# A change to a kernel

A Trainium2 kernel in Tile for eight cores. Each change is traced through the code before it is run; then its result is given, and at the end why.

## The inputs

From the reference program:

~~~python
kernel_name = 'mk_prb_d1_jaxref_r8_a4b6ab'
~~~

The reference program's inputs, by name, type and shape, before any split over the cores:

~~~text
L0_attn_hidden_states: bfloat16 [4, 256, 256]
L0_attn_w_qkv: bfloat16 [256, 8192]
L0_attn_w_z: bfloat16 [256, 4096]
L0_attn_w_b: bfloat16 [256, 32]
L0_attn_w_a: bfloat16 [256, 32]
L0_attn_w_out: bfloat16 [4096, 256]
L0_attn_conv_w: bfloat16 [8192, 4]
L0_attn_dt_bias: bfloat16 [32]
L0_attn_A_log: bfloat16 [32]
L0_attn_norm_weight: bfloat16 [128]
L0_ffn_router_w: bfloat16 [256, 8]
L0_ffn_w1: bfloat16 [8, 256, 1024]
L0_ffn_w2: bfloat16 [8, 512, 256]
L0_ffn_w_gate: bfloat16 [256, 1024]
L0_ffn_w_up: bfloat16 [256, 1024]
L0_ffn_w_down: bfloat16 [1024, 256]
~~~

## The kernel

This version passes the check below. Parts that the changes do not touch are left out, as marked.

~~~python
import numpy as np
import ml_dtypes
import concourse.bass as bass
import concourse.tile as tile
from concourse import mybir
A = mybir.AluOpType
AF = mybir.ActivationFunctionType
BF = mybir.dt.bfloat16
F32 = mybir.dt.float32
CORES = ("core_a", "core_b", "hbm")
def input_shard_spec():
    return {
        "L0_attn_w_z": (None, CORES),
        "L0_attn_w_b": (None, CORES),
        "L0_attn_w_a": (None, CORES),
        "L0_attn_w_out": (CORES, None),
        "L0_attn_dt_bias": (CORES,),
        "L0_attn_A_log": (CORES,),
        "L0_ffn_w1": (CORES, None, None),
        "L0_ffn_w2": (CORES, None, None),
        "L0_ffn_w_gate": (None, CORES),
        "L0_ffn_w_up": (None, CORES),
        "L0_ffn_w_down": (CORES, None),
    }
def bc(ap, axis, n):
    shape = list(ap.shape)
    shape[axis] = n
    return ap.broadcast_to(shape)
def _consts():
# ... lines 30 to 40 left out
    return np.concatenate([ident, sl, u, np.tile(neg, (1, 4)), nstr, ic, bdn], axis=1).astype(ml_dtypes.bfloat16)
def kernel(tc: tile.TileContext, ins: dict, outs: list) -> None:
    nc = tc.nc
    V, S, P, T = nc.vector, nc.scalar, nc.gpsimd, nc.tensor
# ... lines 45 to 48 left out
    cdram = nc.inline_tensor(_consts(), name="cmasks")
    low_np = (np.arange(8)[None, :] < np.arange(8)[:, None]).astype(ml_dtypes.bfloat16)
    lowdram = nc.inline_tensor(np.ascontiguousarray(low_np), name="lowmask")
    with tc.sbuf_pool(name="sb", bufs=1) as sb, tc.sbuf_pool(name="wk", bufs=2) as wk, \
            tc.psum_pool(name="pa", bufs=2) as pap, tc.psum_pool(name="pg", bufs=6) as pgp:
        def pa(dtype=F32):
            return pap.tile([128, 512 if dtype == F32 else 1024], dtype, name="pa", tag="pa")
        def pg(dtype=F32):
            return pgp.tile([128, 512 if dtype == F32 else 1024], dtype, name="pg", tag="pg")
        def evac(e, out, in_):
            (S.copy if e else V.tensor_copy)(out=out, in_=in_)
        early = []
        def expln(**kw):
            early.append(S.activation(**kw).ins)
        def silu(out, in_):
            ins_ = S.activation(out=out, in_=in_, func=AF.Silu).ins
            for e in early:
                tc.add_manual_dep(ins_, e.name, mybir.DependencyInfo(mybir.DependencyClass.NoSync, mybir.DependencyReason.DATA), reason="table order")
        def evacn(e, out, in_):
            if e:
                S.activation(out=out, in_=in_, func=AF.Copy, scale=-1.0)
            else:
                V.tensor_scalar(out=out, in0=in_, scalar1=-1.0, scalar2=None, op0=A.mult)
        kt = lambda ap: ap.rearrange("(k p) c -> p k c", p=128)
        xs = sb.tile([128, 8, 256], BF, name="xs", tag="xs")
# ... lines 74 to 76 left out
        cm = sb.tile([128, 3 * 128 + 512 + 256], BF, name="cm")
        nc.scalar.dma_start(out=cm[:], in_=cdram[:, :])
        ident, SL, U = cm[:, 0:128], cm[:, 128:256], cm[:, 256:384]
        NEG4, NSTR, IC, BDN = cm[:, 384:896], cm[:, 896:1024], cm[:, 1024:1088], cm[:, 1088:1152]
        wsm = sb.tile([128, 2, 17], BF, name="wsm")
        dtA = sb.tile([128, 2, 4], BF, name="dtA")
        P.dma_start(out=dtA[:, 0, :], in_=bc(g("attn_dt_bias")[:].rearrange("(o c) -> o c", o=1), 0, 128))
        P.dma_start(out=dtA[:, 1, :], in_=bc(g("attn_A_log")[:].rearrange("(o c) -> o c", o=1), 0, 128))
# ... lines 85 to 88 left out
        wqk = sb.tile([128, 2, 2, 256], BF, name="wqk")
        wv_ = sb.tile([128, 2, 512], BF, name="wv_")
        cw = sb.tile([128, 8, 4], BF, name="cw")
# ... lines 92 to 97 left out
        lowm = sb.tile([128, 8], BF, name="lowm")
# ... lines 99 to 101 left out
        wz = sb.tile([128, 2, 512], BF, name="wz")
        nc.sync.dma_start(out=wz[:], in_=kt(g("attn_w_z")[:, :]))
        w1 = sb.tile([128, 2, 1024], BF, name="w1")
        nc.sync.dma_start(out=w1[:], in_=g("ffn_w1")[0, :, :].rearrange("(k p) c -> p k c", p=128))
        wga, wup = sb.tile([128, 2, 128], BF, name="wga"), sb.tile([128, 2, 128], BF, name="wup")
        nc.sync.dma_start(out=wga[:], in_=kt(g("ffn_w_gate")[:, :]))
        nc.sync.dma_start(out=wup[:], in_=kt(g("ffn_w_up")[:, :]))
        w2 = sb.tile([128, 4, 256], BF, name="w2")
        nc.sync.dma_start(out=w2[:], in_=g("ffn_w2")[0, :, :].rearrange("(k p) c -> p k c", p=128))
        wdn = sb.tile([128, 256], BF, name="wdn")
        nc.sync.dma_start(out=wdn[:], in_=g("ffn_w_down")[:, :])
        wo = sb.tile([128, 4, 256], BF, name="wo")
        nc.sync.dma_start(out=wo[:], in_=kt(g("attn_w_out")[:, :]))
        nw = sb.tile([128, 1], BF, name="nw")
        nc.sync.dma_start(out=nw[:], in_=g("attn_norm_weight")[:].rearrange("(p o) -> p o", o=1))
        xo = sb.tile([128, 256], BF, name="xo")
        nc.sync.dma_start(out=xo[:], in_=x_in[:, :, :].rearrange("b s d -> (b s) d")[bass.ds(pid * 128, 128), :])
        S.preload_act_table_set("natural_log_exp_and_others")
        ones = sb.tile([128, 128], BF, name="ones")
        V.memset(ones[:], 1.0)
        mhalf = sb.tile([128, 16], F32, name="mhalf")
        V.memset(mhalf[:], -0.5)
        phalf = sb.tile([128, 16], F32, name="phalf")
        V.memset(phalf[:], 0.5)
        mx = sb.tile([128, 8, 4, 260], BF, name="mx")
        V.memset(mx[:, :, :, 0:4], 0.0)
        TTF = [sb.tile([128, 4, 4, 128], BF, name=f"TTF{c}") for c in range(2)]
        st = sb.tile([128, 8, 6], F32, name="st")
        mv = sb.tile([128, 8, 2], F32, name="mv")
        rstd = sb.tile([128, 8], F32, name="rstd")
        nmr = sb.tile([128, 8], F32, name="nmr")
        epsc = sb.tile([128, 1], F32, name="epsc")
        V.memset(epsc[:], 1e-5)
        xn = sb.tile([128, 8, 256], BF, name="xn", tag="xn")
        xrT = sb.tile([128, 2, 1024], BF, name="xrT", tag="xrT")
        xnT = sb.tile([128, 2, 1024], BF, name="xnT")
        for hf in range(2):
            hs = slice(4 * hf, 4 * hf + 4)
            for t in range(4 * hf, 4 * hf + 4):
                V.bn_stats(out=st[:, t, :], in_=xs[:, t, :])
                V.bn_aggr(out=mv[:, t, :], in_=st[:, t, :])
            expln(out=rstd[:, hs], in_=mv[:, hs, 1], func=AF.Ln, bias=epsc[:])
            expln(out=rstd[:, hs], in_=rstd[:, hs], func=AF.Exp, scale=-0.5)
            V.scalar_tensor_tensor(out=nmr[:, hs], in0=mv[:, hs, 0], scalar=-1.0, in1=rstd[:, hs], op0=A.mult, op1=A.mult)
            for t in range(4 * hf, 4 * hf + 4):
                V.tensor_scalar(out=xn[:, t, :], in0=xs[:, t, :], scalar1=rstd[:, t:t + 1], scalar2=nmr[:, t:t + 1], op0=A.mult, op1=A.add)
            for k in range(2):
                pt = pg(BF)
                for t in range(4):
                    T.transpose(pt[:, t * 128:(t + 1) * 128], xn[:, hf * 4 + t, k * 128:(k + 1) * 128], ident)
                evac(k, xnT[:, k, hf * 512:(hf + 1) * 512], pt[:, 0:512])
        for hf in range(2):
            for k in range(2):
                pt = pg(BF)
                for t in range(4):
                    T.transpose(pt[:, t * 128:(t + 1) * 128], xs[:, hf * 4 + t, k * 128:(k + 1) * 128], ident)
# ... lines 158 to 163 left out
        for k in range(2):
            T.matmul(cs_ps[:, 0:17], lhsT=ones[:], rhs=wsm[:, k, :], start=(k == 0), stop=(k == 1))
        cs = sb.tile([128, 17], F32, name="cs")
        V.tensor_copy(out=cs[:], in_=cs_ps[:, 0:17])
        pj = sb.tile([128, 8, 17], F32, name="pj")
        pj2 = sb.tile([128, 8, 17], F32, name="pj2")
        b8 = lambda ap, n: bc(ap.unsqueeze(2), 2, n)
        V.tensor_tensor(out=pj[:], in0=ps[:, 0:136].rearrange("p (t c) -> p t c", c=17), in1=b8(rstd[:], 17), op=A.mult)
        V.tensor_tensor(out=pj2[:], in0=b8(nmr[:], 17), in1=bc(cs[:].unsqueeze(1), 1, 8), op=A.mult)
        V.tensor_tensor(out=pj[:], in0=pj[:], in1=pj2[:], op=A.add)
        def proj(ct, mk=pg, flip=0):
            w = lambda k: wqk[:, k, ct // 2, (ct % 2) * 128:(ct % 2) * 128 + 128] if ct < 4 else wv_[:, k, (ct - 4) * 128:(ct - 3) * 128]
            for hf in range(2):
                pp = mk()
                for k in range(2):
                    T.matmul(pp[:], lhsT=w(k), rhs=xnT[:, k, hf * 512:(hf + 1) * 512], start=(k == 0), stop=(k == 1))
                evac((hf + flip) % 2, mx[:, ct, 2 * hf:2 * hf + 2, 4:260], pp[:].rearrange("p (b t) -> p b t", b=2))
        dg = sb.tile([128, 8, 4, 64], BF, name="dg")
        for c in range(8):
            P.tensor_tensor(out=dg[:, c, :, :], in0=bc(IC.unsqueeze(1), 1, 4), in1=bc(cw[:, c, :].unsqueeze(2), 2, 64), op=A.mult)
        for ct in (0, 2, 1, 3):
            proj(ct)
        ab = sb.tile([128, 2, 8, 4], F32, name="ab")
        aa = sb.tile([128, 8, 4], F32, name="aa")
        gg = sb.tile([128, 8, 4], F32, name="gg")
        g16 = sb.tile([128, 8, 4], BF, name="g16")
        beta = sb.tile([128, 8, 4], F32, name="beta")
        lnb = sb.tile([128, 8, 4], F32, name="lnb")
        eA = sb.tile([128, 4], F32, name="eA")
        h8 = lambda ap: bc(ap.unsqueeze(1), 1, 8)
        expln(out=eA[:], in_=dtA[:, 1, :], func=AF.Exp)
        V.tensor_tensor(out=aa[:], in0=pj[:, :, 9:13], in1=h8(dtA[:, 0, :]), op=A.add)
        V.scalar_tensor_tensor(out=ab[:, 0], in0=aa[:], scalar=-1.0, in1=aa[:], op0=A.mult, op1=A.max)
        V.tensor_scalar(out=ab[:, 1], in0=pj[:, :, 13:17], scalar1=-80.0, scalar2=None, op0=A.max)
        expln(out=ab[:], in_=ab[:], func=AF.Exp, scale=-1.0)
        V.tensor_scalar(out=beta[:], in0=ab[:, 1], scalar1=1.0, scalar2=None, op0=A.add)
        expln(out=ab[:], in_=ab[:], func=AF.Ln, bias=1.0)
        V.scalar_tensor_tensor(out=gg[:], in0=aa[:], scalar=0.0, in1=ab[:, 0], op0=A.max, op1=A.add)
        V.scalar_tensor_tensor(out=gg[:], in0=gg[:], scalar=-1.0, in1=h8(eA[:]), op0=A.mult, op1=A.mult)
        V.tensor_scalar(out=lnb[:], in0=ab[:, 1], scalar1=-1.0, scalar2=None, op0=A.mult)
        V.tensor_copy(out=g16[:], in_=gg[:])
        V.reciprocal(out=beta[:], in_=beta[:])
        E = sb.tile([128, 8, 4, 128], BF, name="E")
        NA = sb.tile([128, 8, 4, 128], BF, name="NA")
        EB = sb.tile([128, 8, 4, 64], BF, name="EB")
        E21 = sb.tile([128, 4, 2, 4, 128], BF, name="E21")
        LO, HI = slice(0, 64), slice(64, 128)
        hv2 = (LO, HI)
        def decay(b):
            gU = wk.tile([128, 2, 4, 128], BF, name="gU", tag="gU")
            for c in range(2):
                t = 2 * b + c
                for h in range(4):
                    V.tensor_scalar(out=gU[:, c, h, :], in0=U, scalar1=gg[:, t, h:h + 1], scalar2=None, op0=A.mult)
                sg = pg()
                T.matmul(sg[:], lhsT=ident, rhs=NEG4, start=True, stop=False)
                T.matmul(sg[:], lhsT=SL, rhs=gU[:, c].rearrange("p h i -> p (h i)"), start=False, stop=True)
                if t % 4 != 3:
                    for h in range(4):
                        expln(out=E[:, t, h, :], in_=sg[:, h * 128:(h + 1) * 128], func=AF.Exp, bias=lnb[:, t, h:h + 1])
                else:
                    e0 = wk.tile([128, 4, 128], BF, name="e0", tag="e0")
                    expln(out=e0[:], in_=sg[:].rearrange("p (h i) -> p h i", h=4), func=AF.Exp)
                    for h in range(4):
                        V.tensor_scalar(out=E[:, t, h, :], in0=e0[:, h, :], scalar1=beta[:, t, h:h + 1], scalar2=None, op0=A.mult)
                for hv in hv2:
                    P.tensor_tensor(out=EB[hv, t, :, :], in0=E[hv, t, :, hv], in1=bc(BDN[hv, :].unsqueeze(1), 1, 4), op=A.mult)
            sg = pg()
            T.matmul(sg[:].rearrange("p (h i) -> p h i", h=4), lhsT=SL, rhs=bc(g16[:, 2 * b, :].unsqueeze(2), 2, 128), start=True, stop=False)
            T.matmul(sg[:], lhsT=ones[:], rhs=gU[:, 1].rearrange("p h i -> p (h i)"), start=False, stop=True)
            e0 = wk.tile([128, 4, 128], BF, name="e0", tag="e0")
            expln(out=e0[:], in_=sg[:].rearrange("p (h i) -> p h i", h=4), func=AF.Exp)
            for h in range(4):
                V.tensor_scalar(out=E21[:, b, 0, h, :], in0=e0[:, h, :], scalar1=beta[:, 2 * b, h:h + 1], scalar2=None, op0=A.mult)
        for b in range(4):
            decay(b)
        rw = sb.tile([128, 8], F32, name="rw")
        m8 = sb.tile([128, 8, 8], F32, name="m8")
        for t in range(8):
            V.max(out=m8[:, t, :], in_=pj[:, t, 0:8])
        d2 = sb.tile([128, 8, 2], F32, name="d2")
        V.tensor_tensor(out=d2[:, :, 0], in0=m8[:, :, 1], in1=m8[:, :, 0], op=A.subtract)
        V.tensor_tensor(out=d2[:, :, 1], in0=pj[:, :, 8], in1=m8[:, :, 0], op=A.subtract)
        expln(out=d2[:], in_=d2[:], func=AF.Exp)
        KQ = sb.tile([128, 2, 2, 2, 512], BF, name="KQ")
        sq = sb.tile([128, 2, 2, 2, 512], BF, name="sq", tag="sq")
        for kh in range(2):
            for kq in range(2):
                ct = (1 - kq) * 2 + kh
                pc = [pg(), pg()]
                for j in range(4):
                    for a in range(2):
# ... lines 256 to 270 left out
        ssq = sb.tile([128, 4, 2, 2, 2], F32, name="ssq")
        for th in range(2):
            V.tensor_scalar(out=ssq[:, 2 * th:2 * th + 2].rearrange("p b c k q -> p (b c k q)"), in0=pss[th][:, 0:16], scalar1=1e-6, scalar2=None, op0=A.add)
        rk2 = sb.tile([128, 4, 2, 2], F32, name="rk2")
        V.reciprocal(out=rk2[:], in_=ssq[:, :, :, :, 0])
        rki = sb.tile([128, 4, 2, 2], F32, name="rki")
        P.tensor_tensor(out=rki[:], in0=ssq[:, :, :, :, 0], in1=phalf[:].rearrange("p (b c k) -> p b c k", b=4, c=2), op=A.pow)
        rqc = sb.tile([128, 4, 2, 2], F32, name="rqc")
        G1 = sb.tile([128, 4, 2, 2, 256], BF, name="G1")
        G2 = sb.tile([128, 4, 2, 2, 128], BF, name="G2")
        XTA = [sb.tile([128, 4, 2, 2, 64], BF, name=f"XTA{c}") for c in range(2)]
        def gscale(e, out, in_, sc):
            if e:
                S.activation(out=out, in_=in_, func=AF.Copy, scale=sc)
            else:
                V.tensor_scalar(out=out, in0=in_, scalar1=sc, scalar2=None, op0=A.mult)
        def gram(bl, c):
            n = 256 if c == 0 else 128
            G = G1 if c == 0 else G2
            o = bl * 256 + c * 128
            for kh in range(2):
                pp = [pg(), pg()]
                pv = [p_[:, 0:2 * n].rearrange("p (q t) -> p q t", q=2) for p_ in pp]
                for a in range(2):
                    for th in range(2):
                        T.matmul(pv[th], lhsT=KQ[hv2[th], kh, 0, a, o:o + 128], rhs=KQ[hv2[th], kh, :, a, o:o + n], start=(a == 0), stop=(a == 1), tile_position=(64 * th, 0))
                for th in range(2):
                    b = 2 * th + bl
                    gscale((kh + th) % 2, G[:, b, kh], pv[th], rk2[:, b, c, kh:kh + 1])
            for b in (bl, bl + 2):
                t = 2 * b + c
                for hv in hv2:
                    V.tensor_tensor(out=XTA[c][hv, b], in0=bc(G[hv, b, :, 0:1, hv], 2, 2), in1=EB[hv, t].rearrange("p (s m) j -> p s m j", s=2), op=A.mult)
        km = lambda ap: ap.rearrange("p (k m) i -> p k m i", k=2)
        def np_(t):
            b, c = t // 2, t % 2
            for q, dst in ((0, NA), (1, E)):
                src = G1[:, b, :, q, 0:128] if c == 0 else G2[:, b, :, q, :]
                V.tensor_tensor(out=km(dst[:, t]), in0=bc(src.unsqueeze(2), 2, 2), in1=km(E[:, t]), op=A.mult)
        def np21(b):
            for q in (1, 0):
                V.tensor_tensor(out=km(E21[:, b, q]), in0=bc(G1[:, b, :, q:q + 1, 128:256], 2, 2), in1=km(E21[:, b, 0]), op=A.mult)
        for bl in range(2):
            gram(bl, 0)
        vv = sb.tile([128, 8, 4, 128], BF, name="vv")
        vs = vv
        zs = sb.tile([128, 8, 512], BF, name="zs")
        act = sb.tile([128, 5, 1024], BF, name="act")
        mo = sb.tile([128, 8, 256], BF, name="mo")
        def vconv(b):
            pc = [pa(), pa()]
            for c in range(2):
                for h in range(4):
                    o = (c * 4 + h) * 64
                    for j in range(4):
                        for a in range(2):
                            T.matmul(pc[a][:, o:o + 64], lhsT=mx[hv2[a], 4 + h, b, c * 128 + 1 + j:c * 128 + 129 + j], rhs=dg[hv2[a], 4 + h, j, :], start=(j == 0), stop=(j == 3), tile_position=(64 * a, 0))
            for a in range(2):
                silu(out=vv[:, 2 * b:2 * b + 2, :, 64 * a:64 * a + 64], in_=pc[a][:].rearrange("p (c h x) -> p c h x", c=2, h=4))
            for t in (2 * b, 2 * b + 1):
                for kh in range(2):
                    V.tensor_scalar(out=vs[:, t, 2 * kh:2 * kh + 2, :], in0=vv[:, t, 2 * kh:2 * kh + 2, :], scalar1=rki[:, t // 2, t % 2, kh:kh + 1], scalar2=None, op0=A.mult)
        def zproj(t):
            pz = pa()
            for k in range(2):
                T.matmul(pz[:], lhsT=xnT[:, k, t * 128:(t + 1) * 128], rhs=wz[:, k, :], start=(k == 0), stop=(k == 1))
            silu(out=zs[:, t, :], in_=pz[:])
        def glu(i, hf):
            tk = slice(hf * 512, hf * 512 + 512)
            pgt = pa()
            for k in range(2):
                lw = w1[:, k, i * 128:(i + 1) * 128] if i < 4 else wga[:, k, :]
                T.matmul(pgt[:], lhsT=lw, rhs=xnT[:, k, tk], start=(k == 0), stop=(k == 1))
            sgl = wk.tile([128, 512], BF, name="sgl", tag="sgl")
            silu(out=sgl[:], in_=pgt[:])
            pu = pa()
            for k in range(2):
                lw = w1[:, k, 512 + i * 128:512 + (i + 1) * 128] if i < 4 else wup[:, k, :]
                T.matmul(pu[:], lhsT=lw, rhs=xnT[:, k, tk], start=(k == 0), stop=(k == 1))
            V.tensor_tensor(out=act[:, i, tk], in0=pu[:], in1=sgl[:], op=A.mult)
        def route():
            rt1 = sb.tile([128, 8, 8], F32, name="rt1")
            rt2 = sb.tile([128, 8, 8], F32, name="rt2")
            own = bc(pj[:, :, 8:9], 2, 8)
            V.tensor_tensor(out=rt1[:], in0=pj[:, :, 0:8], in1=own, op=A.is_equal)
            V.tensor_tensor(out=rt1[:], in0=rt1[:], in1=h8(lowm[:]), op=A.mult)
            V.tensor_tensor(out=rt2[:], in0=pj[:, :, 0:8], in1=own, op=A.is_gt)
            V.tensor_tensor(out=rt1[:], in0=rt1[:], in1=rt2[:], op=A.add)
            rank = sb.tile([128, 8], F32, name="rank")
            V.tensor_reduce(out=rank[:], in_=rt1[:], axis=mybir.AxisListType.X, op=A.add)
            den = sb.tile([128, 8], F32, name="den")
            V.tensor_scalar(out=den[:], in0=d2[:, :, 0], scalar1=1.0, scalar2=None, op0=A.add)
            V.reciprocal(out=den[:], in_=den[:])
            V.scalar_tensor_tensor(out=rw[:], in0=rank[:], scalar=1.5, in1=d2[:, :, 1], op0=A.is_lt, op1=A.mult)
            V.tensor_tensor(out=rw[:], in0=rw[:], in1=den[:], op=A.mult)
        def moe_out(t):
            pe_ = pa()
            tk = slice(t * 128, (t + 1) * 128)
            for i in range(4):
                T.matmul(pe_[:, 0:256], lhsT=act[:, i, tk], rhs=w2[:, i, :], start=(i == 0), stop=(i == 3))
            gscale(t % 2, mo[:, t, :], pe_[:, 0:256], rw[:, t:t + 1])
        wos = sb.tile([128, 4, 256], BF, name="wos")
        nwf = sb.tile([128, 1], F32, name="nwf")
        def prep():
            V.tensor_scalar(out=rqc[:], in0=ssq[:, :, :, :, 1], scalar1=1.28e-4, scalar2=None, op0=A.mult)
            V.tensor_copy(out=nwf[:], in_=nw[:])
            P.tensor_scalar(out=wos[:], in0=wo[:], scalar1=nwf[:, 0:1], scalar2=None, op0=A.mult)
            for c in range(2):
                P.memset(TTF[c][HI, :, :, 0:64], 0.0)
        def lv0(c, p, st_):
            B0 = st_["B0"]
            for r in range(2):
                ps_ = pg()
                pv = ps_[:].rearrange("p (b m x) -> p b m x", b=2, m=2)
                for bi in range(2):
                    b = p + 2 * bi
                    for i in range(2):
                        tp = (64 * r, 64 * i)
                        T.matmul(pv[hv2[i], bi, :, 0:64], lhsT=IC[hv2[r], :], rhs=XTA[c][hv2[r], b, i, :, :], start=True, stop=True, tile_position=tp)
                        for m in range(2):
                            T.matmul(pv[hv2[i], bi, m, 64:128], lhsT=XTA[c][hv2[r], b, i, m, :], rhs=IC[hv2[r], :], start=True, stop=True, tile_position=tp)
                evac(r, B0[:, p::2, r], pv)
        def lv1(c, b, st_):
            B0, A1 = st_["B0"], st_["A1"]
            for r in range(2):
                ps_ = pg()
                pv = ps_[:, 0:384].rearrange("p (m x) -> p m x", m=2)
                for i in range(2):
                    tp = (64 * r, 64 * i)
                    T.matmul(pv[hv2[i], :, 64:128], lhsT=IC[hv2[r], :], rhs=B0[hv2[r], b, i, :, 0:64], start=True, stop=True, tile_position=tp, skip_group_check=True)
                    T.matmul(pv[hv2[i], :, 64:128], lhsT=IC[hv2[r], :], rhs=bc(IC[hv2[r], :].unsqueeze(1), 1, 2), start=False, stop=True, tile_position=tp, skip_group_check=True)
                    for m in range(2):
                        Xb, XTb = B0[hv2[r], b, i, m, 64:128], B0[hv2[r], b, i, m, 0:64]
                        T.matmul(pv[hv2[i], m, 0:64], lhsT=Xb, rhs=XTb, start=True, stop=True, tile_position=tp, skip_group_check=True)
                        T.matmul(pv[hv2[i], m, 128:192], lhsT=XTb, rhs=Xb, start=True, stop=True, tile_position=tp, skip_group_check=True)
                evac(r, A1[:, b, r], pv)
        def lvg(c, b, src, dst):
            for r in range(2):
                ps_ = pg()
                pv = ps_[:, 0:384].rearrange("p (m x) -> p m x", m=2)
                for i in range(2):
                    tp = (64 * r, 64 * i)
                    for m in range(2):
                        s_ = src[hv2[r], b, i, m, :]
                        T.matmul(pv[hv2[i], m, 0:128], lhsT=s_[:, 128:192], rhs=s_[:, 0:128], start=True, stop=True, tile_position=tp, skip_group_check=True)
                        T.matmul(pv[hv2[i], m, 128:192], lhsT=s_[:, 0:64], rhs=s_[:, 128:192], start=True, stop=True, tile_position=tp, skip_group_check=True)
                    T.matmul(pv[hv2[i], :, 64:128], lhsT=IC[hv2[r], :], rhs=src[hv2[r], b, i, :, 64:128], start=False, stop=True, tile_position=tp, skip_group_check=True)
                evac((r + b) % 2, dst[:, b, r], pv)
        def lv4(c, p, st_):
            A3, B4 = st_["A3"], st_["B4"]
            for r in range(2):
                ps_ = pg()
                pv = ps_[:].rearrange("p (b m x) -> p b m x", b=2, m=2)
                for bi in range(2):
                    b = p + 2 * bi
                    for i in range(2):
                        tp = (64 * r, 64 * i)
                        for m in range(2):
                            s_ = A3[hv2[r], b, i, m, :]
                            T.matmul(pv[hv2[i], bi, m, 0:64], lhsT=s_[:, 128:192], rhs=s_[:, 64:128], start=True, stop=True, tile_position=tp, skip_group_check=True)
                            T.matmul(pv[hv2[i], bi, m, 64:128], lhsT=s_[:, 0:64], rhs=s_[:, 128:192], start=True, stop=True, tile_position=tp, skip_group_check=True)
                        T.matmul(pv[hv2[i], bi, :, 0:64], lhsT=IC[hv2[r], :], rhs=A3[hv2[r], b, i, :, 64:128], start=False, stop=True, tile_position=tp, skip_group_check=True)
                        T.matmul(pv[hv2[i], bi, :, 64:128], lhsT=IC[hv2[r], :], rhs=bc(IC[hv2[r], :].unsqueeze(1), 1, 2), start=False, stop=True, tile_position=tp, skip_group_check=True)
                evac(r, B4[:, p::2, r], pv)
        def lv5(c, p, st_):
            B4, TS = st_["B4"], st_["TS"]
            for r in range(2):
                ps_ = pg()
                pv = ps_[:].rearrange("p (b m x) -> p b m x", b=2, m=2)
                for bi in range(2):
                    b = p + 2 * bi
                    for i in range(2):
                        tp = (64 * r, 64 * i)
                        for m in range(2):
                            tt, xi = B4[hv2[r], b, i, m, 0:64], B4[hv2[r], b, i, m, 64:128]
                            T.matmul(pv[hv2[i], bi, m, 0:64], lhsT=xi, rhs=tt, start=True, stop=True, tile_position=tp)
                            T.matmul(pv[hv2[i], bi, m, 64:128], lhsT=tt, rhs=xi, start=True, stop=True, tile_position=tp)
                bs, hs = slice(p, 4, 2), slice(2 * r, 2 * r + 2)
                evac(r, TS[:, bs, hs, :], pv[:, :, :, 64:128])
                evac(r, TTF[c][LO, bs, hs, 0:64], pv[LO, :, :, 0:64])
                evac(r, TTF[c][HI, bs, hs, 64:128], pv[HI, :, :, 0:64])
        def mrg1(c, p, st_):
            TS, W = st_["TS"], st_["W"]
            bs = slice(p, 4, 2)
            for a in range(2):
                r0, r1 = slice(64 * a, 64 * a + 32), slice(64 * a + 32, 64 * a + 64)
                ps_ = pg()
                pv = ps_[:, 0:256].rearrange("p (b h x) -> p b h x", b=2, h=4)
                for bi in range(2):
                    for h in range(4):
                        b = p + 2 * bi
                        T.matmul(pv[r1, bi, h, :], lhsT=NA[r0, 2 * b + c, h, r1], rhs=TS[r0, b, h, 0:32], start=True, stop=True, tile_position=(64 * a, 64 * a + 32))
                evacn(a, W[r1, bs], pv[r1])
        def mrg2(c, p, st_):
            TS, W = st_["TS"], st_["W"]
# ... lines 466 to 482 left out
        def mrg3(c, p, st_):
            TS, W6 = st_["TS"], st_["W6"]
            ps_ = pg()
            pv = ps_[:].rearrange("p (b h x) -> p b h x", b=2, h=4)
            for bi in range(2):
                for h in range(4):
                    b = p + 2 * bi
                    T.matmul(pv[HI, bi, h, :], lhsT=NA[LO, 2 * b + c, h, HI], rhs=TS[LO, b, h, :], start=True, stop=True, tile_position=(0, 64))
            evacn(p, W6[HI, p::2], pv[HI])
        def mrg4(c, p, st_):
            W6 = st_["W6"]
            ps_ = pg()
            pv = ps_[:].rearrange("p (b h x) -> p b h x", b=2, h=4)
            for bi in range(2):
                for h in range(4):
                    b = p + 2 * bi
                    T.matmul(pv[LO, bi, h, :], lhsT=W6[HI, b, h, :], rhs=TTF[c][HI, b, h, HI], start=True, stop=True, tile_position=(64, 0))
            evac(1 - p, TTF[c][LO, p::2, :, HI], pv[LO])
        def wave_tiles(c):
            mk = lambda n, sh: sb.tile([128, 4] + sh, BF, name=f"{n}_{c}", tag="sq" if n == "A1" else n)
            return {"B0": mk("B0", [2, 2, 128]), "A1": mk("A1", [2, 2, 192]), "B2": mk("B2", [2, 2, 192]), "A3": mk("A3", [2, 2, 192]),
                    "B4": mk("B4", [2, 2, 128]), "TS": mk("TS", [4, 64]), "W": mk("W", [4, 32]), "W6": mk("W6", [4, 64])}
        def levels(c, st_):
            for p in range(2):
                lv0(c, p, st_)
            for b in (0, 2, 1, 3):
                lv1(c, b, st_)
            for b in (0, 2, 1, 3):
                lvg(c, b, st_["A1"], st_["B2"])
            for b in (0, 2, 1, 3):
                lvg(c, b, st_["B2"], st_["A3"])
            for f in (lv4, lv5):
                for p in range(2):
                    f(c, p, st_)
        def merges(c, st_):
            for f in (mrg1, mrg2, mrg3, mrg4):
                for p in range(2):
                    f(c, p, st_)
        part = sb.tile([128, 8, 256], BF, name="part", tag="xrT")
        Y = sb.tile([128, 8, 4, 128], BF, name="Y")
        R1 = sb.tile([128, 4, 4, 128], BF, name="R1")
        po_, rr_, og_ = {}, {}, {}
        def ysolve(t, mk):
            b, c = t // 2, t % 2
            py = mk()
            rhs = vs[:, t] if c == 0 else R1[:, b]
            for h in range(4):
                T.matmul(py[:, h * 128:(h + 1) * 128], lhsT=TTF[c][:, b, h, :], rhs=rhs[:, h, :], start=True, stop=True)
            evac(b % 2, Y[:, t].rearrange("p h c -> p (h c)"), py[:])
        def cross(b, mk):
            px = mk()
            for h in range(4):
                T.matmul(px[:, h * 128:(h + 1) * 128], lhsT=E21[:, b, 0, h, :], rhs=Y[:, 2 * b, h, :], start=True, stop=True)
            V.tensor_tensor(out=R1[:, b].rearrange("p h c -> p (h c)"), in0=vs[:, 2 * b + 1].rearrange("p h c -> p (h c)"), in1=px[:], op=A.subtract)
        def ocalc(t, mk):
            b, c = t // 2, t % 2
            po = mk()
            po_[t] = po
            for h in range(4):
                hs = slice(h * 128, (h + 1) * 128)
                T.matmul(po[:, hs], lhsT=E[:, t, h, :], rhs=Y[:, t, h, :], start=True, stop=(c == 0))
                if c == 1:
                    T.matmul(po[:, hs], lhsT=E21[:, b, 1, h, :], rhs=Y[:, 2 * b, h, :], start=False, stop=True)
            ss = wk.tile([128, 4], F32, name="ss", tag="ss", bufs=4)
            junk = wk.tile([128, 128], BF, name="junk", tag="junk")
            for h in range(4):
                S.activation(out=junk[:], in_=po[:, h * 128:(h + 1) * 128], func=AF.Square, accum_out=ss[:, h:h + 1])
            rr = wk.tile([128, 2, 2], F32, name="rr", tag="rr", bufs=4)
            V.scalar_tensor_tensor(out=rr[:], in0=ss[:].rearrange("p (k h) -> p k h", k=2), scalar=1.0 / 128, in1=bc(rqc[:, b, c, :].unsqueeze(2), 2, 2), op0=A.mult, op1=A.add)
            r = wk.tile([128, 4], F32, name="r", tag="r", bufs=4)
            P.tensor_tensor(out=r[:], in0=rr[:].rearrange("p k h -> p (k h)"), in1=mhalf[:, 0:4], op=A.pow)
            rr_[t] = r
        def ogate(t):
            og = zs[:, t, :]
            for h in range(4):
                hs = slice(h * 128, (h + 1) * 128)
                V.scalar_tensor_tensor(out=og[:, hs], in0=po_[t][:, hs], scalar=rr_[t][:, h:h + 1], in1=zs[:, t, hs], op0=A.mult, op1=A.mult)
            og_[t] = og
        def oproj(t, mk):
            pt = mk(BF)
            for h in range(4):
                T.transpose(pt[:, h * 128:(h + 1) * 128], og_[t][:, h * 128:(h + 1) * 128], ident)
            oT = wk.tile([128, 512], BF, name="oT", tag="oT", bufs=2)
            S.copy(out=oT[:], in_=pt[:, 0:512])
            tk = slice(t * 128, (t + 1) * 128)
            pf = mk()
            T.matmul(pf[:, 0:256], lhsT=act[:, 4, tk], rhs=wdn[:], start=True, stop=False)
            for h in range(4):
                T.matmul(pf[:, 0:256], lhsT=oT[:, h * 128:(h + 1) * 128], rhs=wos[:, h, :], start=False, stop=(h == 3))
            V.tensor_tensor(out=part[:, t, :], in0=pf[:, 0:256], in1=mo[:, t, :], op=A.add)
        st0 = wave_tiles(0)
        levels(0, st0)
        for t in (0, 4, 2, 6):
            np_(t)
        prep()
        merges(0, st0)
        for bl in range(2):
            gram(bl, 1)
        for h in range(4):
            proj(4 + h, pa, h)
        for b in (0, 2, 1, 3):
            vconv(b)
        for b in (0, 2, 1, 3):
            ysolve(2 * b, pa)
        st1 = wave_tiles(1)
        levels(1, st1)
        for b in (0, 2, 1, 3):
            np21(b)
            cross(b, pa)
        for t in (1, 5, 3, 7):
            np_(t)
        merges(1, st1)
        for t in (0, 4, 2, 6):
            zproj(t)
        for b in (0, 2, 1, 3):
            ocalc(2 * b, pa)
            ogate(2 * b)
        for b in (0, 2, 1, 3):
            ysolve(2 * b + 1, pg)
        for t in (1, 5, 3, 7):
            zproj(t)
        for b in (0, 2, 1, 3):
            ocalc(2 * b + 1, pg)
            ogate(2 * b + 1)
        route()
        for i in (4, 0, 1, 2, 3):
            for hf in range(2):
                glu(i, hf)
        for t in (0, 4, 2, 6, 1, 5, 3, 7):
            moe_out(t)
            oproj(t, pa)
        from concourse.kernels.custom_comms import mesh
        parts = sb.tile([128, 8, 256], BF, name="parts", tag="xn")
        mesh.tile_mesh_alltoall_device(tc, parts[:], part[:], "R p S c -> S p R c", replica_groups=groups)
        s1 = sb.tile([128, 4, 256], F32, name="s1", tag="sq")
        V.tensor_tensor(out=s1[:], in0=parts[:, 0:4], in1=parts[:, 4:8], op=A.add)
        V.tensor_tensor(out=s1[:, 0:2], in0=s1[:, 0:2], in1=s1[:, 2:4], op=A.add)
        V.tensor_tensor(out=s1[:, 0], in0=s1[:, 0], in1=s1[:, 1], op=A.add)
        fin = sb.tile([128, 256], BF, name="fin")
        V.tensor_tensor(out=fin[:], in0=s1[:, 0], in1=xo[:], op=A.add)
        every = sb.tile([128, 8, 256], BF, name="every", tag="xs")
        mesh.tile_mesh_allgather_device(tc, every[:], fin[:], "R p c -> S p R c", replica_groups=groups)
        nc.sync.dma_start(out=out[:, :, :].rearrange("b (h p) d -> p (b h) d", p=128), in_=every[:])
~~~

## The check

Each version is built for the chip and then run in the instruction-level simulator with its race detector on. The run must end, and the outputs must be finite and agree with the reference within bounds. A version can fail by a data race, a semaphore race, a deadlock, NaN or inf, wrong values, a read of memory that it has not written, or a refusal by the build. The simulator fills memory that was never written with NaN and refuses most reads of bytes that still belong to an earlier tile. Tile gives a tile its slot at its first write; tiles of one tag take their slots in the order in which the code first writes them, while other ready work may be reordered; a deadlock over slots is found when the kernel is built. The race detector takes semaphore waits and drains, with what follows from them, as order. Queue order serves between TensorE's matmuls and transposes, except in the row-tile case below; on another engine it does not order a compute instruction's write after an earlier compute instruction's read, whatever the distance. It also counts as data races, when nothing orders them, two engines on one PSUM bank and 32-partition quadrant, reads included; two matmuls from different row tiles of one tiling mode into one bank and quadrant; and two Pool instructions in which different Q7 cores both read or both write the same 16 partitions, the cores being counted from each operand's start partition. A wait on an engine's compute instruction covers its earlier compute instructions. Most reads of SBUF or PSUM bytes last written under another tensor's name are refused, padding included.

## Change 1, to the kernel above

~~~diff
--- before.py
+++ after.py
@@ -50,11 +50,18 @@
     low_np = (np.arange(8)[None, :] < np.arange(8)[:, None]).astype(ml_dtypes.bfloat16)
     lowdram = nc.inline_tensor(np.ascontiguousarray(low_np), name="lowmask")
     with tc.sbuf_pool(name="sb", bufs=1) as sb, tc.sbuf_pool(name="wk", bufs=2) as wk, \
-            tc.psum_pool(name="pa", bufs=2) as pap, tc.psum_pool(name="pg", bufs=6) as pgp:
+            tc.psum_pool(name="pa", bufs=2) as pap, tc.psum_pool(name="pg", bufs=4) as pgp, \
+            tc.psum_pool(name="pf", bufs=2) as pfp:
         def pa(dtype=F32):
             return pap.tile([128, 512 if dtype == F32 else 1024], dtype, name="pa", tag="pa")
         def pg(dtype=F32):
             return pgp.tile([128, 512 if dtype == F32 else 1024], dtype, name="pg", tag="pg")
+        def pf(dtype=F32):
+            return pfp.tile([128, 512 if dtype == F32 else 1024], dtype, name="pf", tag="pf")
+        turn = [0]
+        def evx():
+            turn[0] += 1
+            return "AADAD"[turn[0] % 5] == "A"
         def evac(e, out, in_):
             (S.copy if e else V.tensor_copy)(out=out, in_=in_)
         early = []
@@ -126,6 +133,9 @@
         mx = sb.tile([128, 8, 4, 260], BF, name="mx")
         V.memset(mx[:, :, :, 0:4], 0.0)
         TTF = [sb.tile([128, 4, 4, 128], BF, name=f"TTF{c}") for c in range(2)]
+        warm = pa()
+        for _ in range(12):
+            T.matmul(warm[:].rearrange("p (h i) -> p h i", h=4), lhsT=ones[:], rhs=bc(ones[:].unsqueeze(1), 1, 4), start=True, stop=True)
         st = sb.tile([128, 8, 6], F32, name="st")
         mv = sb.tile([128, 8, 2], F32, name="mv")
         rstd = sb.tile([128, 8], F32, name="rstd")
@@ -144,7 +154,10 @@
             expln(out=rstd[:, hs], in_=rstd[:, hs], func=AF.Exp, scale=-0.5)
             V.scalar_tensor_tensor(out=nmr[:, hs], in0=mv[:, hs, 0], scalar=-1.0, in1=rstd[:, hs], op0=A.mult, op1=A.mult)
             for t in range(4 * hf, 4 * hf + 4):
-                V.tensor_scalar(out=xn[:, t, :], in0=xs[:, t, :], scalar1=rstd[:, t:t + 1], scalar2=nmr[:, t:t + 1], op0=A.mult, op1=A.add)
+                if hf == 0:
+                    S.activation(out=xn[:, t, :], in_=xs[:, t, :], func=AF.Identity, scale=rstd[:, t:t + 1], bias=nmr[:, t:t + 1])
+                else:
+                    V.tensor_scalar(out=xn[:, t, :], in0=xs[:, t, :], scalar1=rstd[:, t:t + 1], scalar2=nmr[:, t:t + 1], op0=A.mult, op1=A.add)
             for k in range(2):
                 pt = pg(BF)
                 for t in range(4):
@@ -171,13 +184,15 @@
         V.tensor_tensor(out=pj[:], in0=ps[:, 0:136].rearrange("p (t c) -> p t c", c=17), in1=b8(rstd[:], 17), op=A.mult)
         V.tensor_tensor(out=pj2[:], in0=b8(nmr[:], 17), in1=bc(cs[:].unsqueeze(1), 1, 8), op=A.mult)
         V.tensor_tensor(out=pj[:], in0=pj[:], in1=pj2[:], op=A.add)
-        def proj(ct, mk=pg, flip=0):
+        def proj(ct, mk=pf, flip=0):
             w = lambda k: wqk[:, k, ct // 2, (ct % 2) * 128:(ct % 2) * 128 + 128] if ct < 4 else wv_[:, k, (ct - 4) * 128:(ct - 3) * 128]
             for hf in range(2):
                 pp = mk()
                 for k in range(2):
                     T.matmul(pp[:], lhsT=w(k), rhs=xnT[:, k, hf * 512:(hf + 1) * 512], start=(k == 0), stop=(k == 1))
                 evac((hf + flip) % 2, mx[:, ct, 2 * hf:2 * hf + 2, 4:260], pp[:].rearrange("p (b t) -> p b t", b=2))
+        for c in range(2):
+            P.memset(TTF[c][64:128, :, :, 0:64], 0.0)
         dg = sb.tile([128, 8, 4, 64], BF, name="dg")
         for c in range(8):
             P.tensor_tensor(out=dg[:, c, :, :], in0=bc(IC.unsqueeze(1), 1, 4), in1=bc(cw[:, c, :].unsqueeze(2), 2, 64), op=A.mult)
@@ -205,7 +220,6 @@
         V.reciprocal(out=beta[:], in_=beta[:])
         E = sb.tile([128, 8, 4, 128], BF, name="E")
         NA = sb.tile([128, 8, 4, 128], BF, name="NA")
-        EB = sb.tile([128, 8, 4, 64], BF, name="EB")
         E21 = sb.tile([128, 4, 2, 4, 128], BF, name="E21")
         LO, HI = slice(0, 64), slice(64, 128)
         hv2 = (LO, HI)
@@ -213,12 +227,15 @@
             gU = wk.tile([128, 2, 4, 128], BF, name="gU", tag="gU")
             for c in range(2):
                 t = 2 * b + c
-                for h in range(4):
-                    V.tensor_scalar(out=gU[:, c, h, :], in0=U, scalar1=gg[:, t, h:h + 1], scalar2=None, op0=A.mult)
-                sg = pg()
+                if b % 2:
+                    P.tensor_tensor(out=gU[:, c], in0=bc(U.unsqueeze(1), 1, 4), in1=bc(g16[:, t, :].unsqueeze(2), 2, 128), op=A.mult)
+                else:
+                    for h in range(4):
+                        V.tensor_scalar(out=gU[:, c, h, :], in0=U, scalar1=gg[:, t, h:h + 1], scalar2=None, op0=A.mult)
+                sg = pa()
                 T.matmul(sg[:], lhsT=ident, rhs=NEG4, start=True, stop=False)
                 T.matmul(sg[:], lhsT=SL, rhs=gU[:, c].rearrange("p h i -> p (h i)"), start=False, stop=True)
-                if t % 4 != 3:
+                if b % 2 == 0:
                     for h in range(4):
                         expln(out=E[:, t, h, :], in_=sg[:, h * 128:(h + 1) * 128], func=AF.Exp, bias=lnb[:, t, h:h + 1])
                 else:
@@ -226,15 +243,10 @@
                     expln(out=e0[:], in_=sg[:].rearrange("p (h i) -> p h i", h=4), func=AF.Exp)
                     for h in range(4):
                         V.tensor_scalar(out=E[:, t, h, :], in0=e0[:, h, :], scalar1=beta[:, t, h:h + 1], scalar2=None, op0=A.mult)
-                for hv in hv2:
-                    P.tensor_tensor(out=EB[hv, t, :, :], in0=E[hv, t, :, hv], in1=bc(BDN[hv, :].unsqueeze(1), 1, 4), op=A.mult)
-            sg = pg()
+            sg = pa()
             T.matmul(sg[:].rearrange("p (h i) -> p h i", h=4), lhsT=SL, rhs=bc(g16[:, 2 * b, :].unsqueeze(2), 2, 128), start=True, stop=False)
             T.matmul(sg[:], lhsT=ones[:], rhs=gU[:, 1].rearrange("p h i -> p (h i)"), start=False, stop=True)
-            e0 = wk.tile([128, 4, 128], BF, name="e0", tag="e0")
-            expln(out=e0[:], in_=sg[:].rearrange("p (h i) -> p h i", h=4), func=AF.Exp)
-            for h in range(4):
-                V.tensor_scalar(out=E21[:, b, 0, h, :], in0=e0[:, h, :], scalar1=beta[:, 2 * b, h:h + 1], scalar2=None, op0=A.mult)
+            expln(out=E21[:, b, 0], in_=sg[:].rearrange("p (h i) -> p h i", h=4), func=AF.Exp)
         for b in range(4):
             decay(b)
         rw = sb.tile([128, 8], F32, name="rw")
@@ -245,7 +257,7 @@
         V.tensor_tensor(out=d2[:, :, 0], in0=m8[:, :, 1], in1=m8[:, :, 0], op=A.subtract)
         V.tensor_tensor(out=d2[:, :, 1], in0=pj[:, :, 8], in1=m8[:, :, 0], op=A.subtract)
         expln(out=d2[:], in_=d2[:], func=AF.Exp)
-        KQ = sb.tile([128, 2, 2, 2, 512], BF, name="KQ")
+        KQ = sb.tile([128, 2, 2, 2, 512], BF, name="KQ", tag="KQ")
         sq = sb.tile([128, 2, 2, 2, 512], BF, name="sq", tag="sq")
         for kh in range(2):
             for kq in range(2):
@@ -299,8 +311,10 @@
                     gscale((kh + th) % 2, G[:, b, kh], pv[th], rk2[:, b, c, kh:kh + 1])
             for b in (bl, bl + 2):
                 t = 2 * b + c
+                GB = wk.tile([128, 2, 1, 64], BF, name="GB", tag="GB", bufs=4)
                 for hv in hv2:
-                    V.tensor_tensor(out=XTA[c][hv, b], in0=bc(G[hv, b, :, 0:1, hv], 2, 2), in1=EB[hv, t].rearrange("p (s m) j -> p s m j", s=2), op=A.mult)
+                    V.tensor_tensor(out=GB[hv], in0=G[hv, b, :, 0:1, hv], in1=bc(BDN[hv, :].unsqueeze(1), 1, 2).unsqueeze(2), op=A.mult)
+                    V.tensor_tensor(out=XTA[c][hv, b], in0=bc(GB[hv], 2, 2), in1=E[hv, t, :, hv].rearrange("p (s m) j -> p s m j", s=2), op=A.mult)
         km = lambda ap: ap.rearrange("p (k m) i -> p k m i", k=2)
         def np_(t):
             b, c = t // 2, t % 2
@@ -308,6 +322,8 @@
                 src = G1[:, b, :, q, 0:128] if c == 0 else G2[:, b, :, q, :]
                 V.tensor_tensor(out=km(dst[:, t]), in0=bc(src.unsqueeze(2), 2, 2), in1=km(E[:, t]), op=A.mult)
         def np21(b):
+            for h in range(4):
+                V.tensor_scalar(out=E21[:, b, 0, h, :], in0=E21[:, b, 0, h, :], scalar1=beta[:, 2 * b, h:h + 1], scalar2=None, op0=A.mult)
             for q in (1, 0):
                 V.tensor_tensor(out=km(E21[:, b, q]), in0=bc(G1[:, b, :, q:q + 1, 128:256], 2, 2), in1=km(E21[:, b, 0]), op=A.mult)
         for bl in range(2):
@@ -318,7 +334,7 @@
         act = sb.tile([128, 5, 1024], BF, name="act")
         mo = sb.tile([128, 8, 256], BF, name="mo")
         def vconv(b):
-            pc = [pa(), pa()]
+            pc = [pf(), pf()]
             for c in range(2):
                 for h in range(4):
                     o = (c * 4 + h) * 64
@@ -331,19 +347,19 @@
                 for kh in range(2):
                     V.tensor_scalar(out=vs[:, t, 2 * kh:2 * kh + 2, :], in0=vv[:, t, 2 * kh:2 * kh + 2, :], scalar1=rki[:, t // 2, t % 2, kh:kh + 1], scalar2=None, op0=A.mult)
         def zproj(t):
-            pz = pa()
+            pz = pf()
             for k in range(2):
                 T.matmul(pz[:], lhsT=xnT[:, k, t * 128:(t + 1) * 128], rhs=wz[:, k, :], start=(k == 0), stop=(k == 1))
             silu(out=zs[:, t, :], in_=pz[:])
         def glu(i, hf):
             tk = slice(hf * 512, hf * 512 + 512)
-            pgt = pa()
+            pgt = pf()
             for k in range(2):
                 lw = w1[:, k, i * 128:(i + 1) * 128] if i < 4 else wga[:, k, :]
                 T.matmul(pgt[:], lhsT=lw, rhs=xnT[:, k, tk], start=(k == 0), stop=(k == 1))
             sgl = wk.tile([128, 512], BF, name="sgl", tag="sgl")
             silu(out=sgl[:], in_=pgt[:])
-            pu = pa()
+            pu = pf()
             for k in range(2):
                 lw = w1[:, k, 512 + i * 128:512 + (i + 1) * 128] if i < 4 else wup[:, k, :]
                 T.matmul(pu[:], lhsT=lw, rhs=xnT[:, k, tk], start=(k == 0), stop=(k == 1))
@@ -364,7 +380,7 @@
             V.scalar_tensor_tensor(out=rw[:], in0=rank[:], scalar=1.5, in1=d2[:, :, 1], op0=A.is_lt, op1=A.mult)
             V.tensor_tensor(out=rw[:], in0=rw[:], in1=den[:], op=A.mult)
         def moe_out(t):
-            pe_ = pa()
+            pe_ = pf()
             tk = slice(t * 128, (t + 1) * 128)
             for i in range(4):
                 T.matmul(pe_[:, 0:256], lhsT=act[:, i, tk], rhs=w2[:, i, :], start=(i == 0), stop=(i == 3))
@@ -374,9 +390,7 @@
         def prep():
             V.tensor_scalar(out=rqc[:], in0=ssq[:, :, :, :, 1], scalar1=1.28e-4, scalar2=None, op0=A.mult)
             V.tensor_copy(out=nwf[:], in_=nw[:])
-            P.tensor_scalar(out=wos[:], in0=wo[:], scalar1=nwf[:, 0:1], scalar2=None, op0=A.mult)
-            for c in range(2):
-                P.memset(TTF[c][HI, :, :, 0:64], 0.0)
+            V.tensor_scalar(out=wos[:], in0=wo[:], scalar1=nwf[:, 0:1], scalar2=None, op0=A.mult)
         def lv0(c, p, st_):
             B0 = st_["B0"]
             for r in range(2):
@@ -389,7 +403,7 @@
                         T.matmul(pv[hv2[i], bi, :, 0:64], lhsT=IC[hv2[r], :], rhs=XTA[c][hv2[r], b, i, :, :], start=True, stop=True, tile_position=tp)
                         for m in range(2):
                             T.matmul(pv[hv2[i], bi, m, 64:128], lhsT=XTA[c][hv2[r], b, i, m, :], rhs=IC[hv2[r], :], start=True, stop=True, tile_position=tp)
-                evac(r, B0[:, p::2, r], pv)
+                evac(evx(), B0[:, p::2, r], pv)
         def lv1(c, b, st_):
             B0, A1 = st_["B0"], st_["A1"]
             for r in range(2):
@@ -403,7 +417,7 @@
                         Xb, XTb = B0[hv2[r], b, i, m, 64:128], B0[hv2[r], b, i, m, 0:64]
                         T.matmul(pv[hv2[i], m, 0:64], lhsT=Xb, rhs=XTb, start=True, stop=True, tile_position=tp, skip_group_check=True)
                         T.matmul(pv[hv2[i], m, 128:192], lhsT=XTb, rhs=Xb, start=True, stop=True, tile_position=tp, skip_group_check=True)
-                evac(r, A1[:, b, r], pv)
+                evac(evx(), A1[:, b, r], pv)
         def lvg(c, b, src, dst):
             for r in range(2):
                 ps_ = pg()
@@ -415,7 +429,7 @@
                         T.matmul(pv[hv2[i], m, 0:128], lhsT=s_[:, 128:192], rhs=s_[:, 0:128], start=True, stop=True, tile_position=tp, skip_group_check=True)
                         T.matmul(pv[hv2[i], m, 128:192], lhsT=s_[:, 0:64], rhs=s_[:, 128:192], start=True, stop=True, tile_position=tp, skip_group_check=True)
                     T.matmul(pv[hv2[i], :, 64:128], lhsT=IC[hv2[r], :], rhs=src[hv2[r], b, i, :, 64:128], start=False, stop=True, tile_position=tp, skip_group_check=True)
-                evac((r + b) % 2, dst[:, b, r], pv)
+                evac(evx(), dst[:, b, r], pv)
         def lv4(c, p, st_):
             A3, B4 = st_["A3"], st_["B4"]
             for r in range(2):
@@ -431,7 +445,7 @@
                             T.matmul(pv[hv2[i], bi, m, 64:128], lhsT=s_[:, 0:64], rhs=s_[:, 128:192], start=True, stop=True, tile_position=tp, skip_group_check=True)
                         T.matmul(pv[hv2[i], bi, :, 0:64], lhsT=IC[hv2[r], :], rhs=A3[hv2[r], b, i, :, 64:128], start=False, stop=True, tile_position=tp, skip_group_check=True)
                         T.matmul(pv[hv2[i], bi, :, 64:128], lhsT=IC[hv2[r], :], rhs=bc(IC[hv2[r], :].unsqueeze(1), 1, 2), start=False, stop=True, tile_position=tp, skip_group_check=True)
-                evac(r, B4[:, p::2, r], pv)
+                evac(evx(), B4[:, p::2, r], pv)
         def lv5(c, p, st_):
             B4, TS = st_["B4"], st_["TS"]
             for r in range(2):
@@ -446,9 +460,10 @@
                             T.matmul(pv[hv2[i], bi, m, 0:64], lhsT=xi, rhs=tt, start=True, stop=True, tile_position=tp)
                             T.matmul(pv[hv2[i], bi, m, 64:128], lhsT=tt, rhs=xi, start=True, stop=True, tile_position=tp)
                 bs, hs = slice(p, 4, 2), slice(2 * r, 2 * r + 2)
-                evac(r, TS[:, bs, hs, :], pv[:, :, :, 64:128])
-                evac(r, TTF[c][LO, bs, hs, 0:64], pv[LO, :, :, 0:64])
-                evac(r, TTF[c][HI, bs, hs, 64:128], pv[HI, :, :, 0:64])
+                e_ = evx()
+                evac(e_, TS[:, bs, hs, :], pv[:, :, :, 64:128])
+                evac(e_, TTF[c][LO, bs, hs, 0:64], pv[LO, :, :, 0:64])
+                evac(e_, TTF[c][HI, bs, hs, 64:128], pv[HI, :, :, 0:64])
         def mrg1(c, p, st_):
             TS, W = st_["TS"], st_["W"]
             bs = slice(p, 4, 2)
@@ -519,7 +534,7 @@
                 for p in range(2):
                     f(c, p, st_)
         part = sb.tile([128, 8, 256], BF, name="part", tag="xrT")
-        Y = sb.tile([128, 8, 4, 128], BF, name="Y")
+        Y = sb.tile([128, 8, 4, 128], BF, name="Y", tag="KQ")
         R1 = sb.tile([128, 4, 4, 128], BF, name="R1")
         po_, rr_, og_ = {}, {}, {}
         def ysolve(t, mk):
@@ -574,31 +589,30 @@
         levels(0, st0)
         for t in (0, 4, 2, 6):
             np_(t)
-        prep()
         merges(0, st0)
         for bl in range(2):
             gram(bl, 1)
+        st1 = wave_tiles(1)
+        levels(1, st1)
         for h in range(4):
-            proj(4 + h, pa, h)
+            proj(4 + h, pf, h)
         for b in (0, 2, 1, 3):
             vconv(b)
         for b in (0, 2, 1, 3):
             ysolve(2 * b, pa)
-        st1 = wave_tiles(1)
-        levels(1, st1)
-        for b in (0, 2, 1, 3):
             np21(b)
             cross(b, pa)
         for t in (1, 5, 3, 7):
             np_(t)
         merges(1, st1)
+        prep()
+        for b in (0, 2, 1, 3):
+            ysolve(2 * b + 1, pa)
         for t in (0, 4, 2, 6):
             zproj(t)
         for b in (0, 2, 1, 3):
             ocalc(2 * b, pa)
             ogate(2 * b)
-        for b in (0, 2, 1, 3):
-            ysolve(2 * b + 1, pg)
         for t in (1, 5, 3, 7):
             zproj(t)
         for b in (0, 2, 1, 3):
@@ -610,9 +624,10 @@
                 glu(i, hf)
         for t in (0, 4, 2, 6, 1, 5, 3, 7):
             moe_out(t)
+        for t in (0, 4, 2, 6, 1, 5, 3, 7):
             oproj(t, pa)
         from concourse.kernels.custom_comms import mesh
-        parts = sb.tile([128, 8, 256], BF, name="parts", tag="xn")
+        parts = sb.tile([128, 8, 256], BF, name="parts")
         mesh.tile_mesh_alltoall_device(tc, parts[:], part[:], "R p S c -> S p R c", replica_groups=groups)
         s1 = sb.tile([128, 4, 256], F32, name="s1", tag="sq")
         V.tensor_tensor(out=s1[:], in0=parts[:, 0:4], in1=parts[:, 4:8], op=A.add)
@@ -620,6 +635,6 @@
         V.tensor_tensor(out=s1[:, 0], in0=s1[:, 0], in1=s1[:, 1], op=A.add)
         fin = sb.tile([128, 256], BF, name="fin")
         V.tensor_tensor(out=fin[:], in0=s1[:, 0], in1=xo[:], op=A.add)
-        every = sb.tile([128, 8, 256], BF, name="every", tag="xs")
+        every = sb.tile([128, 8, 256], BF, name="every")
         mesh.tile_mesh_allgather_device(tc, every[:], fin[:], "R p c -> S p R c", replica_groups=groups)
         nc.sync.dma_start(out=out[:, :, :].rearrange("b (h p) d -> p (b h) d", p=128), in_=every[:])
~~~

### Trace

1. Hunks in order.
 - PSUM pools: `pg` goes from 6 to 4 buffers and a new `pf` gets 2. `evx` is a five-step engine pattern.
 - `warm`: 12 matmuls into a `pa` tile.
 - `xn` of the first half is made by ScalarE `Identity`.
 - `proj` takes `pf`. The `TTF` memsets move up, before `dg`.
 - `EB` goes. `decay` uses `pa`, and odd `b` builds `gU` on Pool and takes the `e0` path. `E21[:, b, 0]` receives the raw exponential.
 - `KQ` gets tag `KQ`. `gram` gets a `GB` tile (tag `GB`, 4 buffers). `np21` applies `beta`.
 - `vconv`, `zproj`, `glu`, `moe_out` take `pf`. `wos` moves to VectorE.
 - The level evacuations use `evx()`. `Y` gets tag `KQ`.
 - The final sequence: `levels(1)` before the v projection, `ysolve`/`np21`/`cross` fused, `prep` later, odd `ysolve` on `pa` and earlier, `moe_out` split from `oproj`.
 - `parts` and `every` lose their shared tags.

2. PSUM count. `pa` 2 + `pg` 4 + `pf` 2 = 8 tiles, each 512 fp32 or 1024 bf16 = 2048 bytes, so one bank each. The Trainium skill's PSUM page gives 8 banks of 2 KiB per partition. It fits exactly.

3. Space in SBUF. `EB` frees 8·4·64·2 = 4096 bytes. `KQ` is 2·2·2·512·2 = 8192 and `Y` is 8·4·128·2 = 8192, so sharing saves 8192. `parts` and `every` add 4096 each, and `GB` adds 2·64·2·4 = 1024. The net is −3072 bytes, so no shortage arises.

4. `warm`. It reads `ones`, memset earlier on VectorE. The output is viewed as [128,4,128] and the rhs is broadcast to [128,4,128], 512 columns. Nothing reads it. Does its slot come back? Its release depends only on TensorE accesses. The next printed `pa` users have full 128 rows (`sg` with `lhsT=ident`). Lines 158 to 163 create `ps` and `cs_ps` out of sight; the printed `cs_ps` matmul with `lhsT=ones[:]` also has 128 rows. No different row tile meets it in that bank on these lines.

5. `xn`, first half. `scale=rstd[:, t:t + 1], bias=nmr[:, t:t + 1]` are [128,1] fp32 operands, and ScalarE computes func(scale·in+bias), so the value equals the old one. Both operands are written just above. The skill calls identity a filler function in every table set. It is not in `early`, but the first `silu` depends through data on work that consumes `xn`.

6. `TTF`. The memset covers partitions 64–127, columns 0–63. `lv5` writes LO 0:64 and HI 64:128, and `mrg4` writes LO 64:128. All four quarters are written before `ysolve`. The literal 64:128 stands before `HI` is defined, so the name is not needed. Could Pool cores clash? Counted from start partition 64, cores 0–3 write `TTF`; the following `dg` instruction has cores 4–7 on partitions 64–127, but of `dg`, reading `IC` and `cw`. The check also counts it as a data race, whatever the bytes, when different Q7 cores write the same 16 partitions and nothing orders them; the two memsets and `dg` touch disjoint bytes. No shared byte is found.

7. `decay`, b=0: t=0,1 use VectorE for `gU` and ScalarE with the `lnb` bias. b=1: t=2,3 use Pool, `U.unsqueeze(1)` to [128,4,128] times `g16[:, t, :]` broadcast to the same shape. `g16` is bf16 of `gg`, complete before `decay`. The contents of `U` are built in `_consts`, which is left out; for a 0/±1 mask the two roundings agree, and otherwise they differ by one bf16 rounding. The multiplication by `beta` is exp(`lnb`), because `ab[:, 1]` becomes ln(1+e^-x) and `beta` is its reciprocal form. b=3 repeats b=1. All three Pool operands start at partition 0.

8. `sg` from `pa`: three per `b`, each released by its exponentials before the third one needs the first slot. Accessors of each tile stand before the next-but-one first write in the code, so no slot cycle closes.

9. `E21`. The raw exponential is rounded to bf16 as `e0` was, then multiplied in `np21(b)` by `beta[:, 2 * b, h:h + 1]` for h=0..3. After that q=1 reads `E21[:, b, 0]`, and q=0 overwrites it in place. `cross` reads q=0 afterwards; `ocalc` of odd t reads q=1. Each `b` is scaled exactly once. The values hold.

10. `gram`. `GB[hv]` is [64,2,1,64], as is `G[hv, b, :, 0:1, hv]`; BDN goes [64,64] → [64,1,64] → [64,2,64] → [64,2,1,64]. The second operation broadcasts axis 2 to 2 and meets `E[hv, t, :, hv]` as [64,2,2,64]. Inputs start in the same quadrant (0 with 0, 64 with 64). Both halves of `GB` are written before their own reads.

11. Is `E` still raw when `gram` reads it? For c=0, `gram(bl, 0)` stands before `np_` of 0,4,2,6. For c=1, `gram(bl, 1)` stands before `np_` of 1,5,3,7, which comes after `levels(1)`. The write in `np_` therefore follows both reads as a tracked dependency. The product G·BDN·E is merely reassociated.

12. `pg` at 4. `gram` holds two, the levels one per `r`, and the conv `pc` two. Where `pss` comes from is in lines 256 to 270, left out; two `pc` plus two `pss` would be four. `mrg2` is left out too. On the printed lines no call needs more than two live `pg` tiles.

13. `KQ`/`Y`. `Y` is first written in `ysolve(0)`, in the loop after `gram(1, 1)`, the last reader of `KQ` by the printed lines. Every accessor of `KQ` precedes it in code, so the slot frees. `Y[:, t]` is written whole (512 columns) before `cross` and `ocalc` read it, so no stale `KQ` byte is read.

14. Wave tiles. `merges(0)` stands before `levels(1)`, so `TS_0`, `W_0`, `W6_0` are done before their tags pass on. `A1_1` takes tag `sq` after `lvg` has consumed `A1_0`. `evac` writes all 192 columns for both m, so every read is covered. `s1` follows `A1_1` and its whole extent is written by its first add.

15. `evx`. Within `lv5`, `e_` is taken once, so all three evacuations of one bank use one engine. Elsewhere there is one evacuation per bank. Two engines on one bank do not arise, and both engine forms accept these fp32 PSUM reads.

16. `pf`. `vconv` holds two, one row tile each, released by the two `silu`. `glu` takes `pgt`, then `pu`; next trip `pgt` waits for the previous `pgt` release by `silu`. `moe_out` holds one. Inside `oproj` the local `pf = mk()` shadows the function, but `oproj` never calls the outer one. The conv matmuls meet `proj` slots only after an evacuation whose completion gates the slot.

17. Tail order. `ysolve(2b)` needs `TTF[0]` from `merges(0)` and `vs` from `vconv`. The odd `ysolve` needs `R1` and `TTF[1]`, both earlier. `prep` sets `rqc` and `wos` before `ocalc` and `oproj`. `ocalc(2b, pa)` is released by its `ogate` before the second next. `silu` depends on `early` entries that all stand earlier, and none of them waits on a `silu`.

18. `moe_out` fills all eight `mo` slices before `oproj`. `oproj` holds `pt` and `pf` in two `pa` slots; `pt` is freed by `S.copy`. `wos` on VectorE has an fp32 [128,1] scalar, which is legal. `parts` and `every` have own bytes, which removes slot sharing with `xn` and `xs`.

19. Weighing: no failure follows from the printed lines. The riskiest new access is `Y` in the old `KQ` bytes; it closes with `gram(bl, 1)` standing before the first `ysolve`. The remaining doubt lies in `pg` at 4 against the unseen `pss` and `mrg2` lines. A pass is forecast.

Verdict before the run: it passes the check (chance of passing: 85 in 100).

### Result

The version passed the check.

## Why change 1 passed

A near version read memory that it had not written, or went out of bounds:

~~~text
concourse.bass_interp.WorkerFailure: Worker process crashed during simulation: 1 (exit code 1), 2 (exit code 1), 3 (exit code 1), 4 (exit code 1), 5 (exit code 1), 6 (exit code 1), 7 (exit code 1), 8 (exit code 1)
Worker 1 raised RuntimeError: Attempt to read data for sbuf tensor TTF0_162 (id: 27) accessed memory that's partially uninitialized
(The other workers' errors are in this exception's `raised`, and on stderr.)
~~~

From that version to this one:

~~~diff
--- before.py
+++ after.py
@@ -192,4 +192,6 @@
                     T.matmul(pp[:], lhsT=w(k), rhs=xnT[:, k, hf * 512:(hf + 1) * 512], start=(k == 0), stop=(k == 1))
                 evac((hf + flip) % 2, mx[:, ct, 2 * hf:2 * hf + 2, 4:260], pp[:].rearrange("p (b t) -> p b t", b=2))
+        for c in range(2):
+            P.memset(TTF[c][64:128, :, :, 0:64], 0.0)
         dg = sb.tile([128, 8, 4, 64], BF, name="dg")
         for c in range(8):
@@ -390,6 +392,4 @@
             V.tensor_copy(out=nwf[:], in_=nw[:])
             V.tensor_scalar(out=wos[:], in0=wo[:], scalar1=nwf[:, 0:1], scalar2=None, op0=A.mult)
-            for c in range(2):
-                P.memset(TTF[c][HI, :, :, 0:64], 0.0)
         def lv0(c, p, st_):
             B0 = st_["B0"]
~~~

The easiest place to break was the zero block of `TTF`, because the change moves its memset. `ysolve` multiplies by `lhsT=TTF[c][:, b, h, :]`, all 128 partitions and 128 columns. The printed writers cover three quarters: `lv5` writes `[LO, ..., 0:64]` and `[HI, ..., 64:128]`, and `mrg4` writes `[LO, ..., HI]`. The quarter `[HI, ..., 0:64]` has no other printed writer than the memset.

In the original, `prep()` with that memset ran before `merges(0, st0)`, ahead of every `ysolve`. The change calls `prep()` after `merges(1, st1)`, while `ysolve(2 * b, pa)` stands earlier. The added `P.memset(TTF[c][64:128, :, :, 0:64], 0.0)` before `dg` keeps the quarter written first.

The near version differs only in leaving the memset inside `prep`. Its message says a read of `TTF0_162` touched memory "partially uninitialized", which fits `ysolve` of an even tile reading `TTF[0]` before `prep`. The message names the tensor but not the reading instruction, so that instruction is likely, not shown. The deciding rule, that reading never-written bytes fails, comes from the check and the message. Tile's dependencies follow code order, so a later memset cannot serve an earlier read.

On a chip. No chip run of this version is shown, and a pass in the simulator leaves that open.

The trace in hindsight. Step 6 decided it: it lists the four quarters of `TTF` and finds all written before `ysolve`. It did not say that `prep` now comes after the even `ysolve`, and step 19 named `Y` in the `KQ` bytes as the riskiest access instead.

Step 9 holds: `np21` applies `beta` once to each `b` and fills q=1 before it overwrites q=0, `cross` reads q=0, and `ocalc` of odd t reads q=1. No number fails on recount: 4096, 8192, 1024 and the net −3072 are right.

Steps 4, 7 and 12 leaned on left-out lines (158 to 163, `_consts`, 256 to 270 and `mrg2`). The pass settles, for the simulator, the doubt over four `pg` buffers.

To carry over. When a change moves a call that also initializes part of a buffer, or moves that buffer's first reader earlier, list every quarter the reader touches and confirm that each has a writer earlier in the code.
